# A change to a kernel

A Trainium2 kernel in raw Bass. Each change is traced through the code before it is run; then its result is given, and at the end why.

## The inputs

From the reference program:

~~~python
kernel_name = 'mk_vit_tower_d2_tok_img768_r4_514183'
~~~

The reference program's inputs, by name, type and shape:

~~~text
x: float32 [16, 3, 96, 96]
L0_tok_W_proj: float32 [192, 768]
L0_tok_b_proj: float32 [192]
L0_attn_w_qkv: float32 [192, 576]
L0_attn_w_out: float32 [192, 192]
L0_attn_b_out: float32 [192]
L0_attn_ln_g: float32 [192]
L0_attn_ln_b: float32 [192]
L0_ffn_phi: float32 [192, 64, 1]
L0_ffn_scale: float32 [1]
L0_ffn_w1: float32 [64, 192, 768]
L0_ffn_b1: float32 [64, 768]
L0_ffn_w2: float32 [64, 768, 192]
L0_ffn_b2: float32 [64, 192]
L1_attn_in_proj_w: float32 [384, 192]
L1_attn_x_proj_w: float32 [44, 192]
L1_attn_dt_proj_w: float32 [192, 12]
L1_attn_dt_proj_b: float32 [192]
L1_attn_A_log: float32 [192, 16]
L1_attn_D_param: float32 [192]
L1_attn_out_proj_w: float32 [192, 384]
L1_attn_conv_x_w: float32 [192, 1, 4]
L1_attn_conv_z_w: float32 [192, 1, 4]
L1_ffn_ln_gamma: float32 [192]
L1_ffn_ln_beta: float32 [192]
L1_ffn_router_w: float32 [192, 8]
L1_ffn_w1: float32 [8, 192, 768]
L1_ffn_w2: float32 [8, 768, 192]
~~~

## The kernel

This version passes the check below. Parts that the changes do not touch are left out, as marked.

~~~python
import numpy as np
import concourse.bass as bass
from concourse import mybir
from contextlib import ExitStack
B, L, D = 16, 36, 192
T = B * L
PD = 768
H = D // 2
NH, HD = 12, 16
NE, FF = 64, 768
NS, DTR, TAPS = 16, 12, 4
NX, TOPK = 8, 2
LN_EPS = 1e-5
LOG1P_MAX = 0.125
LOG1P = (0.15590593948099316, -0.2454479896579373, 0.3331359025735257, -0.4999969678046037, 0.9999999925054689)
RSQRT_GUESS = float(0x5F3759DF)
PAIR = 2 * L
NT = T // PAIR
KP = PD // 128
QUAD = 4
NQ = NE // QUAD
RING = 4
ROUNDS = NQ // RING
NFT = 3
KF = FF // 128
HALF = B // 2
TH = HALF * L
CC = D // 64
XD = DTR + 2 * NS
NG = 4
TT = 5
TP = TT * 128
LAST = T - (TT - 1) * 128
C_ID, C_HEAD, C_VM, C_BM, C_IOTA = 0, 128, 134, 326, 328
C_W = 336
W_QKV, W_OUT, W_PHI, W_RT, W_PHIS = 0, 3 * D, 4 * D, 4 * D + NE, 4 * D + NE + NX
W_W = 4 * D + NE + NX
R_BP, R_LG, R_LB, R_FG, R_FB = range(5)
K_CX, K_CZ, K_D, K_DT, K_AL, K_SC = 0, 12, 24, 27, 30, 78
K_W = 79
S_IN, S_XP, S_DT, S_OUT = 0, 768, 1032, 1416
S_W = S_OUT + 2 * CC * D
def build_tower(nc, patches, w_patch, consts, half_w, rows, cols, b1t, b2n, scan_w, w1q, w2q, f1, f2, out):
    fp32 = mybir.dt.float32
    ALU = mybir.AluOpType
    ACT = mybir.ActivationFunctionType
    AX = mybir.AxisListType.X
    ds = bass.ds
    MULT, ADD, SUB, MAX = ALU.mult, ALU.add, ALU.subtract, ALU.max
    ctx = ExitStack()
    with ctx:
        def sb(name, shape, dt=fp32):
            return ctx.enter_context(nc.sbuf_tensor(name, shape, dt))
        def sem(name):
            return ctx.enter_context(nc.semaphore(name))
# ... lines 56 to 59 left out
        cst = sb("cst", [128, C_W])
        ident = cst[:, C_ID:C_ID + 128]
# ... lines 62 to 66 left out
        hA = sb("hA", [PAIR, NT, D])
        ones = sb("ones", [128, 128])
        phin = sb("phin", [128, 2, NE])
        bn = sb("bn", [128, NT, 6])
        mv = sb("mv", [128, NT, 2])
        rs = [sb(f"rs{k}", [128, 64]) for k in range(5)]
        mxs = sb("mxs", [128, 4, NH])
        ar = sb("ar", [128, 10264])
        pat = ring[3][:, 0:KP * T].rearrange("p (k t) -> p k t", k=KP)
        wpa = ring[3][:, KP * T:KP * (T + D)].rearrange("p (k d) -> p k d", k=KP)
        def view(first, end, pattern=None, rows_=128, **kw):
            v = ar[0:rows_, first:end]
            return v.rearrange(pattern, **kw) if pattern else v
        xn = view(0, 1536, "p (t d) -> p t d", rows_=PAIR, t=NT)
        ysn = view(0, 1536, "p (t d) -> p t d", t=NT)
        xT = view(1536, 2688, "p (k t) -> p k t", k=2)
        TQ = T + 28
# ... lines 84 to 89 left out
        vbd = [view(8152 + 384 * n, 8536 + 384 * n, "p (b d) -> p b d", b=2) for n in range(2)]
        osb = view(8920, 9112)
        oT = view(9112, 10264, "p (k t) -> p k t", k=2)
        XS = view(1536, 4608, "p (a c e b) -> p a c e b", a=NE // 2, c=3, e=2)
        Lc = view(4608, 5120, "p (t n) -> p t n", rows_=PAIR, t=NT)
        Ld = view(5120, 5696, "p (b m) -> p b m", rows_=NE, b=B)
        cbd = view(5696, 6720, "p (t b n) -> p t b n", rows_=PAIR, t=NT, b=2)
        dbd = view(6720, 7744, "p (t b n) -> p t b n", rows_=PAIR, t=NT, b=2)
        cT = view(9216, 9792, "p (t m) -> p t m", t=NT)
        XSq = [view(9792 + 192 * n, 9984 + 192 * n, "p (a c m) -> p a c m", a=2, c=3) for n in range(2)]
        hs = [view(7680 + 384 * n, 8064 + 384 * n) for n in range(2)]
        hb = view(8448, 8832, "p (t g b) -> p t g b", t=NFT, g=8)
        hg = view(8832, 9216, "p (t g b) -> p t g b", t=NFT, g=8)
        ysb = view(5696, 5696 + RING * D, "p (s d) -> p s d", s=RING)
# ... lines 104 to 109 left out
        def slot1(n, p=128):
            o1[0] += n
            return ring[1][0:p, o1[0] - n:o1[0]]
# ... lines 113 to 126 left out
        GW = NG * TH
# ... lines 128 to 139 left out
        ps = [ctx.enter_context(nc.psum_tensor(f"ps{k}", [128, 512], fp32)) for k in range(8)]
# ... lines 141 to 150 left out
        (dve_step, act_step, pool_step, embedded, xn_ready, x_turned, xT_ready) = map(sem, (
            "dve_step", "act_step", "pool_step", "embedded", "xn_ready", "x_turned", "xT_ready"))
# ... lines 153 to 172 left out
            "down_done", "expert_added"))
        ys_dram = nc.dram_tensor("ys_dram", (NE, B, D), fp32, kind="Internal").ap()
        NUNIT = (NS // NG) * CC
        PADS = 8
        COMB = (0, 1, 4, 5)
        SO = (0, 1, 2, 6, 7)
        block = ctx.enter_context(nc.Block())
        @block.sync
        def _(sp_):
            for k in range(3):
                sp_.dma_start(wpa[:, 2 * k:2 * k + 2, :], w_patch[:, 2 * k:2 * k + 2, :]).then_inc(patch_loaded[k], 16)
                sp_.dma_start(pat[:, 2 * k:2 * k + 2, :], patches[:, 2 * k:2 * k + 2, :]).then_inc(patch_loaded[k], 16)
            sp_.dma_start(row[:, :, :], rows).then_inc(row_loaded, 16)
# ... lines 186 to 189 left out
            def load_quad(s, quad):
                sp_.dma_start(ring[s][:, 0:W1N], w1q[quad, :, :]).then_inc(w1_loaded[s], 16)
                sp_.dma_start(ring[s][:, W1N:2 * W1N], w2q[quad, :, :]).then_inc(w2_loaded[s], 16)
            def store_ys(s, quad):
                sp_.wait_ge(ys_ready, quad + 1)
                for q in range(QUAD):
                    p0 = 32 * q + B * (q % 2)
                    sp_.dma_start(ys_dram[ds(QUAD * quad + q, 1), :, :].rearrange("a b d -> (a b) d"), ysb[p0:p0 + B, s, :]).then_inc(ys_stored[s], 16)
            def load_ys(n0, n1):
                for s in range(RING):
                    sp_.wait_ge(ys_stored[s], 16 * n1 // RING)
                for odd in range(2):
                    sp_.dma_start(ysn[64 * odd + n0:64 * odd + n1, :, :], ys_dram[n0:n1, odd:B:2, :]).then_inc(ys_moved, 16)
# ... lines 203 to 225 left out
            for t in range(NT):
                a, end = PAIR * t, PAIR * (t + 1)
                while a < end:
                    m = min(end, (a // 128 + 1) * 128) - a
                    sp_.dma_start(hB[a % 128:a % 128 + m, a // 128, :], hA[a - PAIR * t:a - PAIR * t + m, t, :]).then_inc(resid_moved, 16)
                    a += m
                    n += 1
# ... lines 233 to 242 left out
        NMOVE = 0
# ... lines 244 to 248 left out
        YMOVE = 4
        @block.gpsimd
        def _(gp):
            gp.memset(ones[:, :], 1.0).then_inc(padded, 1)
            gp.wait_ge(padded, 1)
            for first, end, value in ((1536, 3896, 1.0), (9112, 10264, 1.0), (5048, 5912, 0.0), (5912, 6776, 1.0), (7640, 8152, 1.0), (8152, 8920, 0.0)):
                gp.memset(ar[96:128, first:end], value).then_inc(padded, 1)
            gp.wait_ge(padded, PADS - 1)
            gp.memset(qT[0:H, :, T:TQ], 0.0).then_inc(padded, 1)
# ... lines 258 to 260 left out
            def pool_link(ins):
                nonlocal steps
                ins.then_inc(pool_step, 1)
                steps += 1
                gp.wait_ge(pool_step, steps)
            def add_attention(g):
                two = slice(2 * g, 2 * g + 2)
                gp.wait_ge(an_ready, g + 1)
                pool_link(nc.gpsimd.tensor_tensor(xn[:, two, :], xn[:, two, :], row[0:PAIR, R_LG:R_LG + 1, :].to_broadcast([PAIR, 2, D]), MULT))
                pool_link(nc.gpsimd.tensor_tensor(xn[:, two, :], xn[:, two, :], row[0:PAIR, R_LB:R_LB + 1, :].to_broadcast([PAIR, 2, D]), ADD))
                nc.gpsimd.tensor_tensor(hA[:, two, :], hA[:, two, :], xn[:, two, :], ADD).then_inc(h1_ready, 1)
            gp.wait_ge(qk_saved, 8)
            for t in range(NT):
                if t == 6:
                    add_attention(0)
                if t >= 1:
                    gp.wait_ge(scores_done, t)
                for g in range(2):
                    ins = nc.gpsimd.tensor_tensor(
                        kbd[0:H, g, :, :],
                        kT[:, g:g + 1, PAIR * t:PAIR * (t + 1)].to_broadcast([H, 6, PAIR]),
                        cst[0:H, C_HEAD:C_HEAD + 6].rearrange("p (h a) -> p h a", a=1).to_broadcast([H, 6, PAIR]), MULT)
                ins.then_inc(kbd_ready, 1)
            for g in range(1, NT // 2):
                add_attention(g)
            gp.wait_ge(lc_done, 1)
            gp.memset(XS[:, :, :, :, :], 0.0).then_inc(xs_zero, 1)
            gp.wait_ge(xs_ready, 4)
            gp.tensor_copy(XSq[0], XS[:, 0:2, :, :, :].rearrange("p a c e b -> p a c (e b)")).then_inc(xsq_ready, 1)
            gp.tensor_copy(XSq[1], XS[:, 2:4, :, :, :].rearrange("p a c e b -> p a c (e b)")).then_inc(xsq_ready, 1)
            with gp.Fori(0, (NQ - 2) // 2) as r:
                for s in range(2):
                    gp.wait_ge(h_done, 2 * r + s + 1)
                    gp.tensor_copy(XSq[s], XS[:, ds(4 * r + (4 + 2 * s), 2), :, :, :].rearrange("p a c e b -> p a c (e b)")).then_inc(xsq_ready, 1)
            gp.wait_ge(xsq_ready, NQ)
            gp.memset(ar[96:128, 1536:2688], 1.0).then_inc(xT_padded, 1)
            for n in range(2 * NS):
                if n in (0, 30):
# ... lines 299 to 324 left out
        def _(act):
            A = nc.scalar.activation
            act.dma_start(cst[:, :], consts).then_inc(cst_loaded, 16)
            def save_turned(n0, tiles):
                for t in tiles:
                    act.wait_ge(x_turned, n0 + t + 1)
                    A(xT[0:H, :, PAIR * t:PAIR * (t + 1)], ps[t][0:H, 0:2 * PAIR].rearrange("p (k t) -> p k t", k=2), ACT.Copy).then_inc(xT_ready, 1)
            def triple(t):
                if t >= 2:
                    act.wait_ge(v_done, t - 1)
                for k in range(2):
                    ins = A(xR[t % 2][0:H, k, :, :, :], xT[0:H, k, PAIR * t:PAIR * (t + 1)].rearrange("p (b a l) -> p b a l", b=2, a=1).to_broadcast([H, 2, 3, L]), ACT.Copy)
                ins.then_inc(xR_ready, 1)
            act.wait_ge(padded, PADS)
            for half in range(2):
                save_turned(0, range(4 * half, 4 * half + 4))
                for c in (0, 2):
                    n = 4 * half + c
                    act.wait_ge(qk_done, n + 1)
                    A((qT if c < 2 else kT)[0:H, c % 2, half * TH:(half + 1) * TH], ps[n][0:H, 0:TH], ACT.Copy).then_inc(qk_saved, 1)
            act.wait_ge(xT_ready, NT)
            triple(0)
            for i in range(NT + 2):
                if 1 <= i <= NT:
                    t = i - 1
                    act.wait_ge(p_turned, t + 1)
                    if t >= 1:
                        act.wait_ge(av_done, t)
                    A(pT[0:3 * L], ps[2][0:3 * L, :].rearrange("p (g t) -> p g t", g=4), ACT.Copy).then_inc(pT_ready, 1)
                if i + 1 < NT:
                    triple(i + 1)
                if i < NT:
                    act.wait_ge(shifted, i + 1)
                    A(prob[i % 2], prob[i % 2], ACT.Exp, scale=HD ** -0.5).then_inc(exp_done, 1)
                if 2 <= i < NT + 2:
                    t = i - 2
                    act.wait_ge(o_turned, t + 1)
                    A(oT[0:H, :, PAIR * t:PAIR * (t + 1)].rearrange("p k (b l) -> p k b l", b=2),
                      ps[5][0:H, 0:256].rearrange("p (k b l) -> p k b l", k=2, b=2)[:, :, :, 0:L], ACT.Copy).then_inc(oT_ready, 1)
            save_turned(NT, range(NT))
            act.wait_ge(sm_shift, 1)
            A(Ld, Ld, ACT.Exp).then_inc(sm_exp, 1)
            act.wait_ge(sm_shift, 2)
            A(Lc, Lc, ACT.Exp).then_inc(sm_exp, 1)
            act.wait_ge(xs_zero, 1)
            for n, (p0, p1, bank, c, e) in enumerate(((0, 128, 0, 0, 0), (0, 64, 1, 1, 0), (64, 128, 1, 1, 1), (0, 128, 2, 2, 1))):
                act.wait_ge(xs_done, 4)
                A(XS[p0:p1, :, c, e, :].rearrange("p a b -> p b a"), ps[bank][p0:p1, :].rearrange("p (b a) -> p b a", b=B), ACT.Copy).then_inc(xs_ready, 1)
            for n in range(2):
                act.wait_ge(c_turned, n + 1)
                A(cT[:, 4 * n:4 * n + 4, :], ps[6 + n][:, 0:4 * PAIR].rearrange("p (t m) -> p t m", t=4), ACT.Copy).then_inc(cT_ready, 1)
            with act.Fori(0, ROUNDS) as r:
                for s in range(RING):
                    act.wait_ge(h_done, RING * r + s + 1)
                    A(hs[s % 2], ps[s % 2][:, 0:NFT * 128], ACT.Copy).then_inc(h_saved, 1)
                    act.wait_ge(b1_added, RING * r + s + 1)
                    A(hg, hb, ACT.Gelu).then_inc(gelu_done, 1)
            save_turned(2 * NT, range(NT))
            A(negA, col[:, K_AL:K_AL + CC * NS], ACT.Exp).then_inc(act_step, 1)
            for c in range(CC):
                act.wait_ge(in_done, CC + c + 1)
                A(zr[:, c, :, :], ps[CC + c][:, 0:TH].rearrange("p (b l) -> p b l", b=HALF), ACT.Copy).then_inc(z_saved, 1)
            for c in range(CC):
                act.wait_ge(conv_ready, c + 1)
                A(u[:, c, :, :], u[:, c, :, :], ACT.Silu).then_inc(u_ready, 1)
            act.wait_ge(xd_done, 1)
            A(xd, ps[6][0:2 * XD, 0:TH], ACT.Copy).then_inc(xd_saved, 1)
            act.wait_ge(sp_t, 1)
            A(sp[1], sp[0], ACT.Abs).then_inc(sp_act, 1)
            act.wait_ge(sp_act, 1)
            A(sp[1], sp[1], ACT.Exp, scale=-1.0).then_inc(sp_act, 1)
            act.wait_ge(sp_act, 2)
            A(delta, sp[1], ACT.Ln, bias=1.0).then_inc(sp_act, 1)
            bc = [0]
            def save_bc(upto):
                while bc[0] < upto:
                    n = bc[0]
                    act.wait_ge(bc_done, n + 1)
                    A((Bb if n % 2 == 0 else Cb)[:, n // 2, :], ps[6 + n % 2][:, 0:TH], ACT.Copy).then_inc(bc_saved, 1)
                    bc[0] += 1
            act.wait_ge(dA_zeroed, 2)
# ... lines 406 to 421 left out
            for half in range(2):
                p0 = 64 * half
                A(ybd[p0:p0 + 64, CC:2 * CC, half * TH:(half + 1) * TH], zc[p0:p0 + 64, :, :, :].rearrange("p c b l -> p c (b l)"), ACT.Silu).then_inc(z_ready, 1)
            for t in range(TT):
                act.wait_ge(tk_turned, t + 1)
                A(tkT[0:H, :, 128 * t:128 * (t + 1)], ps[t][0:H, 0:256].rearrange("p (k t) -> p k t", k=2), ACT.Copy).then_inc(tkT_ready, 1)
            act.wait_ge(rt_shift, 1)
            A(rt[1], rt[0], ACT.Exp).then_inc(rt_exp, 1)
            with act.Fori(0, NX // 2) as r:
                for s in range(2):
# ... lines 432 to 436 left out
        def _(dve):
            V = nc.vector
            chain = [0]
            def link(ins):
                ins.then_inc(dve_step, 1)
                chain[0] += 1
                dve.wait_ge(dve_step, chain[0])
            def rsqrt(p, n, first=0):
                z, t, y = (rs[k][0:p, first:first + n] for k in (0, 4, 3))
                link(V.tensor_scalar(y.bitcast(mybir.dt.int32), z.bitcast(mybir.dt.int32), -0.5, RSQRT_GUESS, MULT, ADD))
                for _ in range(3):
                    link(V.tensor_tensor(t, y, y, MULT))
                    link(V.scalar_tensor_tensor(out=t, in0=t, scalar=-0.5, in1=z, op0=MULT, op1=MULT))
                    link(V.scalar_tensor_tensor(out=y, in0=t, scalar=1.5, in1=y, op0=ADD, op1=MULT))
            def statistics(x, p, t0, n):
                for t in range(n):
                    ins = V.bn_stats(bn[0:p, t0 + t, :], x[:, t, :])
                link(ins)
                for t in range(n):
                    ins = V.bn_aggr(mv[0:p, t0 + t, :], bn[0:p, t0 + t, :])
                link(ins)
            def deviations(x, p, t0, n):
                statistics(x, p, t0, n)
                link(V.tensor_scalar(rs[0][0:p, t0:t0 + n], mv[0:p, t0:t0 + n, 1], LN_EPS, None, ADD))
                rsqrt(p, n, t0)
            def deviations_twice(x, p, t0, n, first, scale, op, value):
                statistics(x, p, t0, n)
                var, z, r = mv[0:p, t0:t0 + n, 1], rs[0][0:p, first:first + n], rs[4][0:p, first:first + n]
                link(V.tensor_scalar(z, var, LN_EPS, None, ADD))
                link(V.reciprocal(r, z))
                link(V.scalar_tensor_tensor(out=r, in0=r, scalar=scale, in1=var, op0=MULT, op1=MULT))
                link(V.tensor_scalar(rs[0][0:p, first + n:first + 2 * n], r, value, None, op))
                rsqrt(p, 2 * n, first)
            def normalise(dst, x, p, t0, n, first=None):
                first = t0 if first is None else first
                for t in range(n):
                    yield V.tensor_scalar(dst[:, t, :], x[:, t, :], mv[0:p, t0 + t, 0:1], rs[3][0:p, first + t:first + t + 1], SUB, MULT)
            def norm_in_halves(produce):
                n = NT // 2
                for half in range(2):
                    four = slice(half * n, (half + 1) * n)
                    produce(half)
                    deviations(hA[:, four, :], PAIR, half * n, n)
                    for ins in normalise(xn[:, four, :], hA[:, four, :], PAIR, half * n, n):
                        ins.then_inc(xn_ready, 1)
            def rowof(k, p, n):
                return row[0:p, k:k + 1, :].to_broadcast([p, n, D])
            dve.wait_ge(row_loaded, 16)
            def embedding(half):
                for t in range(4 * half, 4 * half + 4):
                    dve.wait_ge(embedded, t + 1)
                    ins = V.tensor_tensor(hA[:, t, :], ps[t][0:PAIR, 0:D], row[0:PAIR, R_BP, :], ADD)
                link(ins)
            norm_in_halves(embedding)
            dve.wait_ge(hw_loaded, 16)
            phi = hw[:, :, W_PHI:W_PHI + NE]
            V.tensor_tensor(phin[:, :, :], phi, phi, MULT).then_inc(phi_sq, 1)
            dve.wait_ge(padded, PADS)
            for half in range(2):
                for c in (1, 3):
                    n = 4 * half + c
                    dve.wait_ge(qk_done, n + 1)
                    V.tensor_copy((qT if c < 2 else kT)[0:H, c % 2, half * TH:(half + 1) * TH], ps[n][0:H, 0:TH]).then_inc(qk_saved, 1)
            for i in range(NT + 4):
                if i < NT:
                    dve.wait_ge(v_done, i + 1)
                    if i >= 2:
                        dve.wait_ge(av_done, i - 1)
                    V.tensor_tensor(vbd[i % 2][0:3 * L], ps[3][0:3 * L, 0:2 * D].rearrange("p (b d) -> p b d", b=2),
                                    cst[0:3 * L, C_VM:C_VM + D].rearrange("p (a d) -> p a d", a=1).to_broadcast([3 * L, 2, D]), MULT).then_inc(vbd_ready, 1)
                    dve.wait_ge(scores_done, i + 1)
                    s3 = ps[i % 2][:, 0:NH * L].rearrange("p (h k) -> p h k", h=NH)
                    link(V.tensor_reduce(mxs[:, 0, :], s3, AX, MAX))
                    if i >= 2:
                        dve.wait_ge(p_turned, i - 1)
                    V.tensor_tensor(prob[i % 2], s3, mxs[:, 0, :].rearrange("p (h a) -> p h a", a=1).to_broadcast([128, NH, L]), SUB).then_inc(shifted, 1)
                if i == 1:
                    dve.wait_ge(phi_sum, 1)
# ... lines 515 to 517 left out
                    link(V.tensor_scalar(rs[3][:, 0:NE], rs[3][:, 0:NE], col[:, K_SC:K_SC + 1], None, MULT))
                    V.tensor_tensor(phin[:, :, :], phi, rs[3][:, 0:NE].rearrange("p (a n) -> p a n", a=1).to_broadcast([128, 2, NE]), MULT).then_inc(phi_ready, 1)
                g = (i - 4) // 2
                if 1 <= i <= NT:
# ... lines 522 to 525 left out
                    V.tensor_tensor(osb.rearrange("p (h d) -> p h d", h=NH), ps[4][:, 0:D].rearrange("p (h d) -> p h d", h=NH),
                                    mxs[:, 2 + t % 2, :].rearrange("p (h a) -> p h a", a=1).to_broadcast([128, NH, HD]), MULT).then_inc(o_ready, 1)
                if i >= 4 and i % 2 == 0:
                    dve.wait_ge(y_done, 2 * g + 2)
                    y2 = ps[6 + g % 2][0:PAIR, 0:2 * D].rearrange("p (t d) -> p t d", t=2)
                    deviations(y2, PAIR, 2 * g, 2)
                    for ins in normalise(xn[:, 2 * g:2 * g + 2, :], y2, PAIR, 2 * g, 2):
                        pass
                    ins.then_inc(an_ready, 1)
                if i < NT:
                    dve.wait_ge(exp_done, i + 1)
                    link(V.tensor_reduce(mxs[:, 1, :], prob[i % 2], AX, ADD))
                    link(V.reciprocal(mxs[:, 2 + i % 2, :], mxs[:, 1, :]))
                if i >= 5 and i % 2 == 1:
                    dve.wait_ge(h1_ready, g + 1)
                    h2t, first = hA[:, 2 * g:2 * g + 2, :], NT + 4 * g
                    deviations_twice(h2t, PAIR, 2 * g, 2, first, float(D), MAX, 1e-24)
                    both = rs[3][0:PAIR, first:first + 2]
                    link(V.tensor_tensor(both, rs[3][0:PAIR, first + 2:first + 4], both, MULT))
                    for ins in normalise(xn[:, 2 * g:2 * g + 2, :], h2t, PAIR, 2 * g, 2, first=first):
                        ins.then_inc(xn_ready, 1)
            dve.wait_ge(ld_done, 2)
            mxd, smd = rs[0][0:NE, 0:B], rs[1][0:NE, 0:B]
            for half in range(2):
                bs = slice(half * HALF, (half + 1) * HALF)
                l3 = ps[half][0:NE, 0:TH].rearrange("p (b m) -> p b m", b=HALF)
                link(V.tensor_reduce(mxd[:, bs], l3, AX, MAX))
                ins = V.tensor_tensor(Ld[:, bs, :], l3, mxd[:, bs].rearrange("p (b a) -> p b a", a=1).to_broadcast([NE, HALF, L]), SUB)
            ins.then_inc(sm_shift, 1)
            dve.wait_ge(lc_done, 1)
            mxc, smc = rs[2][0:PAIR, 0:NT], rs[3][0:PAIR, 0:NT]
            l3 = ps[2][0:PAIR, :].rearrange("p (t n) -> p t n", t=NT)
            link(V.tensor_reduce(mxc, l3, AX, MAX))
            V.tensor_tensor(Lc, l3, mxc.rearrange("p (t a) -> p t a", a=1).to_broadcast([PAIR, NT, NE]), SUB).then_inc(sm_shift, 1)
            dve.wait_ge(sm_exp, 1)
            link(V.tensor_reduce(smd, Ld, AX, ADD))
            link(V.reciprocal(smd, smd))
            V.tensor_tensor(Ld, Ld, smd.rearrange("p (b a) -> p b a", a=1).to_broadcast([NE, B, L]), MULT).then_inc(d_ready, 1)
            dve.wait_ge(d_turned, 1)
            for b in range(2):
                ins = V.tensor_scalar(dbd[:, :, b, :], ps[3][0:PAIR, :].rearrange("p (t n) -> p t n", t=NT), cst[0:PAIR, C_BM + b:C_BM + b + 1], None, MULT)
            ins.then_inc(dbd_ready, 1)
            dve.wait_ge(sm_exp, 2)
            link(V.tensor_reduce(smc, Lc, AX, ADD))
            link(V.reciprocal(smc, smc))
            link(V.tensor_tensor(Lc, Lc, smc.rearrange("p (t a) -> p t a", a=1).to_broadcast([PAIR, NT, NE]), MULT))
            for b in range(2):
                ins = V.tensor_scalar(cbd[:, :, b, :], Lc, cst[0:PAIR, C_BM + b:C_BM + b + 1], None, MULT)
            ins.then_inc(c_ready, 1)
            dve.wait_ge(bias_loaded, 32)
            dve.wait_ge(cT_ready, 2)
            def quad_steps(r):
                for s in range(RING):
                    dve.wait_ge(h_turned, RING * r + s + 1)
                    V.tensor_tensor(hb.rearrange("p t g b -> p (t g) b"), ps[2 + s % 2][:, 0:NFT * 128].rearrange("p (g b) -> p g b", b=B),
                                    b1[:, ds(RING * r + s, 1), :, :].rearrange("p a t g -> p (a t g)").rearrange("p (g a) -> p g a", a=1).to_broadcast([128, NFT * 8, B]), ADD).then_inc(b1_added, 1)
                    dve.wait_ge(ys_done, RING * r + s + 1)
                    if not (isinstance(r, int) and r == 0):
                        dve.wait_ge(ys_stored[s], 16 * QUAD * r)
                    V.tensor_copy(ysb[:, s, :], ps[4 + s % 2][:, 0:D]).then_inc(ys_ready, 1)
# ... lines 586 to 588 left out
            def combined(half):
                for k in range(2 * half, 2 * half + 2):
                    dve.wait_ge(comb_done, k + 1)
                    ins = V.tensor_tensor(hA[:, 2 * k:2 * k + 2, :], ps[COMB[k]][0:PAIR, 0:2 * D].rearrange("p (t d) -> p t d", t=2), hA[:, 2 * k:2 * k + 2, :], ADD)
                ins.then_inc(hA_ready, 1)
                dve.wait_ge(hA_ready, half + 1)
            norm_in_halves(combined)
            dve.wait_ge(act_step, 1)
            V.tensor_scalar(negA, negA, -1.0, None, MULT).then_inc(negA_ready, 1)
            for c in range(CC):
                dve.wait_ge(in_done, c + 1)
# ... lines 600 to 603 left out
                link(V.scalar_tensor_tensor(out=u[:, c, :, 0:L - 1], in0=src[:, :, 1:L], scalar=w[2], in1=u[:, c, :, 0:L - 1], op0=MULT, op1=ADD))
                V.scalar_tensor_tensor(out=u[:, c, :, 0:L - 2], in0=src[:, :, 2:L], scalar=w[3], in1=u[:, c, :, 0:L - 2], op0=MULT, op1=ADD).then_inc(conv_ready, 1)
            for c in range(CC):
                dve.wait_ge(dt_done, c + 1)
# ... lines 608 to 616 left out
            link(V.copy_predicated(delta, du.bitcast(mybir.dt.uint32), sp[2]))
            V.scalar_tensor_tensor(out=delta, in0=sp[0], scalar=0.0, in1=delta, op0=MAX, op1=ADD).then_inc(delta_ready, 1)
            dve.wait_ge(delta_ready, 1)
            dve.wait_ge(u_ready, CC)
            link(V.tensor_tensor(du, delta, u.rearrange("p c b l -> p c (b l)"), MULT))
            for k in range(NUNIT):
# ... lines 623 to 625 left out
                dve.wait_ge(dA_ready, k + 1)
                V.tensor_tensor_scan(hst[k % 2], dA[k % 2], dBu[k % 2], 0.0, MULT, ADD).then_inc(scan_done, 1)
                dve.wait_ge(scan_done, k + 1)
                if k >= 2:
# ... lines 630 to 653 left out
            link(V.tensor_tensor(tk, tk, rowof(R_FG, 128, TT), MULT))
            V.tensor_tensor(tk, tk, rowof(R_FB, 128, TT), ADD).then_inc(tk_ready, 1)
            dve.wait_ge(logit_done, 1)
            lg = ps[5][:, 0:TT * NX].rearrange("p (t e) -> p t e", t=TT)
            m5, s5 = mxs[:, 0, 0:TT], mxs[:, 1, 0:TT]
            def wide(x, n=NX):
                return x.rearrange("p (t a) -> p t a", a=1).to_broadcast([128, TT, n])
            link(V.tensor_reduce(m5, lg, AX, MAX))
            V.tensor_tensor(rt[0], lg, wide(m5), SUB).then_inc(rt_shift, 1)
            dve.wait_ge(rt_exp, 1)
            link(V.tensor_reduce(s5, rt[1], AX, ADD))
# ... lines 665 to 683 left out
            with dve.Fori(0, NX // 2) as r:
                for s in range(2):
                    for t in range(TT):
                        p = 128 if t < TT - 1 else LAST
                        dve.wait_ge(down_done, 2 * TT * r + (TT * s + t + 1))
                        V.scalar_tensor_tensor(out=hB[0:p, t, :], in0=ps[3 + t][0:p, 0:D], scalar=gates[0:p, t, ds(2 * r + s, 1)], in1=hB[0:p, t, :],
                                               op0=MULT, op1=ADD).then_inc(expert_added, 1)
        @block.tensor
        def _(pe):
            mm, tr = nc.tensor.matmul, nc.tensor.transpose
            for k in range(KP):
                if k % 2 == 0:
                    pe.wait_ge(patch_loaded[k // 2], 32)
                for t in range(NT):
                    ins = mm(ps[t][0:PAIR, 0:D], pat[:, k, PAIR * t:PAIR * (t + 1)], wpa[:, k, :], start=(k == 0), stop=(k == KP - 1))
                    if k == KP - 1:
                        ins.then_inc(embedded, 1)
            def turn_tokens(n0, tiles=range(NT)):
                for t in tiles:
                    pe.wait_ge(xn_ready, n0 + t + 1)
                    for k in range(2):
                        ins = tr(ps[t][0:H, k * PAIR:(k + 1) * PAIR], xn[:, t, k * H:(k + 1) * H], ident[0:PAIR, 0:PAIR])
                    ins.then_inc(x_turned, 1)
# ... lines 707 to 709 left out
            for half in range(2):
                turn_tokens(0, range(4 * half, 4 * half + 4))
                pe.wait_ge(xT_ready, 4 * half + 4)
                for c in range(4):
                    for k in range(2):
# ... lines 715 to 721 left out
            for i in range(NT + 3):
                if i >= 3:
# ... lines 724 to 727 left out
                    if t >= 4 and t % 2 == 0:
                        pe.wait_ge(an_ready, t // 2 - 1)
                    for k in range(2):
                        ins = mm(ps[6 + t // 2 % 2][0:PAIR, t % 2 * D:(t % 2 + 1) * D], oT[:, k, PAIR * t:PAIR * (t + 1)], hw[:, k, W_OUT:W_OUT + D], start=(k == 0), stop=(k == 1))
# ... lines 732 to 748 left out
                if i < NT:
# ... lines 750 to 752 left out
                    for b in range(2):
                        t0 = PAIR * i + L * b
                        for g in range(2):
                            ins = mm(ps[i % 2][64 * b:64 * b + 64, g * 6 * L:(g + 1) * 6 * L], qT[:, g, t0:t0 + 64], kbd[:, g, :, b * L:(b + 1) * L], start=True, stop=True)
                    ins.then_inc(scores_done, 1)
                if 1 <= i <= NT:
                    t = i - 1
# ... lines 760 to 769 left out
                    pe.wait_ge(o_ready, t + 1)
                    if t >= 1:
                        pe.wait_ge(oT_ready, t)
                    for k in range(2):
                        ins = tr(ps[5][0:H, k * 128:(k + 1) * 128], osb[:, k * H:(k + 1) * H], ident)
                    ins.then_inc(o_turned, 1)
            turn_tokens(NT)
            pe.wait_ge(xT_ready, 2 * NT)
            for half in range(2):
                for k in range(2):
                    ins = mm(ps[half][0:NE, 0:TH], phin[:, k, :], xT[:, k, half * TH:(half + 1) * TH], start=(k == 0), stop=(k == 1))
                ins.then_inc(ld_done, 1)
            for t in range(NT):
                for k in range(2):
                    ins = mm(ps[2][0:PAIR, t * NE:(t + 1) * NE], xT[:, k, PAIR * t:PAIR * (t + 1)], phin[:, k, :], start=(k == 0), stop=(k == 1))
            ins.then_inc(lc_done, 1)
            pe.wait_ge(d_ready, 1)
            for t in range(NT):
                ins = tr(ps[3][0:PAIR, t * NE:(t + 1) * NE], Ld[:, 2 * t:2 * t + 2, :].rearrange("p b m -> p (b m)"), ident[0:NE, 0:NE])
            ins.then_inc(d_turned, 1)
            pe.wait_ge(dbd_ready, 1)
            for bank, p0, m, d0, e in ((0, 0, 128, 0, 0), (1, 0, 64, 128, 0), (1, 64, 64, 0, 1), (2, 0, 128, 64, 1)):
                for t in range(NT):
                    ins = mm(ps[bank][p0:p0 + m, t * NE:(t + 1) * NE], xn[:, t, d0:d0 + m], dbd[:, t, :, e:NE:2], start=True, stop=True)
                ins.then_inc(xs_done, 1)
            pe.wait_ge(c_ready, 1)
            for t in range(NT):
                ins = tr(ps[6 + t // 4][:, (t % 4) * PAIR:(t % 4 + 1) * PAIR], cbd[:, t, :, :].rearrange("p b n -> p (b n)"), ident[0:PAIR, 0:PAIR])
                if t % 4 == 3:
                    ins.then_inc(c_turned, 1)
            pe.wait_ge(cT_ready, 2)
            with pe.Fori(0, ROUNDS) as r:
                for s in range(RING):
                    pe.wait_ge(w1_loaded[s], 16 * r + 16)
                    pe.wait_ge(xsq_ready, RING * r + s + 1)
                    for c in range(3):
                        for j in range(4):
                            a, fh = j // 2, j % 2
# ... lines 808 to 817 left out
                            for q in range(QUAD):
                                a = q // 2
                                g0 = 4 * a + 2 * fh
                                ins = mm(ps[4 + s % 2][32 * q:32 * q + 32, 0:D], hg[:, t, g0:g0 + 2, :].rearrange("p g b -> p (g b)"), w2s[s][:, q, fh * NFT + t, :],
                                         start=(fh == 0 and t == 0), stop=(fh == 1 and t == NFT - 1))
                    ins.then_inc(ys_done, 1)
            pe.wait_ge(ys_moved, 16 * YMOVE)
            for t in range(NT):
                dst = ps[COMB[t // 2]][0:PAIR, (t % 2) * D:(t % 2 + 1) * D]
                mm(dst, cT[:, t, :], b2[:, :], start=True, stop=False)
                ins = mm(dst, cT[:, t, :], ysn[:, t, :], start=False, stop=True)
                if t % 2:
                    ins.then_inc(comb_done, 1)
            turn_tokens(2 * NT)
            pe.wait_ge(xT_padded, 1)
            pe.wait_ge(xT_ready, 3 * NT)
            pe.wait_ge(scan_w_loaded, 16)
            for c in range(2 * CC):
# ... lines 836 to 844 left out
            for c in range(CC):
                mm(ps[c][:, 0:TH], w_dt[:, c, :], xd, start=True, stop=True).then_inc(dt_done, 1)
            def spread(n):
                if n == 0:
                    pe.wait_ge(sel_ready, 1)
                if n >= 2:
                    pe.wait_ge(bc_saved, n - 1)
                mm(ps[6 + n % 2][:, 0:TH], sel[n], xd, start=True, stop=True).then_inc(bc_done, 1)
            sent = 0
            for k in range(NUNIT + 1):
# ... lines 855 to 892 left out
            def up(s, rnd, e):
                pe.wait_ge(f1_loaded[s], 16 * rnd + 16)
                for n in range(12):
                    f, half = n // 2, n % 2
                    if not (isinstance(e, int) and e == 0 and n < 3):
                        pe.wait_ge(silu_done, 12 * e + (n - 2))
                    for k in range(2):
                        ins = mm(ps[n % 3][:, 0:TH], f1s[s][:, k, f * 128:(f + 1) * 128], tkT[:, k, half * TH:(half + 1) * TH], start=(k == 0), stop=(k == 1))
                    ins.then_inc(up_done, 1)
# ... lines 902 to 923 left out
def layouts(x, L0_tok_W_proj, L0_tok_b_proj, L0_attn_w_qkv, L0_attn_w_out, L0_attn_b_out, L0_attn_ln_g, L0_attn_ln_b,
# ... lines 925 to 928 left out
    C = np.ascontiguousarray
    def halves(w, row=None):
        out = np.zeros((128, 2, w.shape[1]), f4)
        out[0:H] = w.reshape(2, H, -1).transpose(1, 0, 2)
        if row is not None:
            out[H, 1] = row
        return out
# ... lines 936 to 946 left out
    def by_channel(w):
        w = w.reshape(CC, 64, -1).transpose(1, 0, 2).reshape(64, -1)
        return np.concatenate([w, w])
# ... lines 950 to 957 left out
    for half in range(2):
# ... lines 959 to 970 left out
def kernel(**inputs):
    import concourse.bacc as bacc
    from concourse.bass_utils import run_bass_kernel_spmd
    nc = bacc.Bacc("TRN2", target_bir_lowering=False, num_devices=1)
    arrays = layouts(**{k: np.asarray(v) for k, v in inputs.items()})
    names = {k: f"in_{k}_dram" for k in arrays}
    args = {k: nc.dram_tensor(names[k], a.shape, mybir.dt.from_np(a.dtype), kind="ExternalInput").ap() for k, a in arrays.items()}
    out = nc.dram_tensor("out_dram", (T, D), mybir.dt.float32, kind="ExternalOutput").ap()
    build_tower(nc, out=out, **args)
    r = run_bass_kernel_spmd(nc, [{names[k]: a for k, a in arrays.items()}], core_ids=[0])
    return r.results[0]["out_dram"].reshape(B, L, D)
~~~

## The check

Each version is built for the chip and then run in the instruction-level simulator with its race detector on. The run must end, and the outputs must be finite and agree with the reference within bounds. A version can fail by a data race, a semaphore race, a deadlock, NaN or inf, wrong values, a read of memory that it has not written, or a refusal by the build. The simulator fills memory that was never written with NaN and refuses most reads of bytes that still belong to an earlier tile.

## Change 1, to the kernel above

~~~diff
--- before.py
+++ after.py
@@ -93,8 +93,8 @@
         XS = view(1536, 4608, "p (a c e b) -> p a c e b", a=NE // 2, c=3, e=2)
         Lc = view(4608, 5120, "p (t n) -> p t n", rows_=PAIR, t=NT)
         Ld = view(5120, 5696, "p (b m) -> p b m", rows_=NE, b=B)
-        cbd = view(5696, 6720, "p (t b n) -> p t b n", rows_=PAIR, t=NT, b=2)
-        dbd = view(6720, 7744, "p (t b n) -> p t b n", rows_=PAIR, t=NT, b=2)
+        cbd = view(6464, 7488, "p (t b n) -> p t b n", rows_=PAIR, t=NT, b=2)
+        dbd = view(8192, 9216, "p (t b n) -> p t b n", rows_=PAIR, t=NT, b=2)
         cT = view(9216, 9792, "p (t m) -> p t m", t=NT)
         XSq = [view(9792 + 192 * n, 9984 + 192 * n, "p (a c m) -> p a c m", a=2, c=3) for n in range(2)]
         hs = [view(7680 + 384 * n, 8064 + 384 * n) for n in range(2)]
@@ -176,6 +176,12 @@
         PADS = 8
         COMB = (0, 1, 4, 5)
         SO = (0, 1, 2, 6, 7)
+        XS_BANKS = ((4, 5, 6), (7, 0, 1))
+        XS_PARTS = ((0, 0, 128, 0, 0), (1, 0, 64, 128, 0), (1, 64, 64, 0, 1), (2, 0, 128, 64, 1))
+        def slot_inputs(half, n):
+            c, p0, m, _, e = XS_PARTS[n]
+            bs = slice(half * HALF, (half + 1) * HALF)
+            return (XS[p0:p0 + m, :, c, e, bs].rearrange("p a b -> p b a"), ps[XS_BANKS[half][c]][p0:p0 + m, half * 4 * NE:(half + 1) * 4 * NE].rearrange("p (b a) -> p b a", b=HALF))
         block = ctx.enter_context(nc.Block())
         @block.sync
         def _(sp_):
@@ -281,11 +287,14 @@
                         kT[:, g:g + 1, PAIR * t:PAIR * (t + 1)].to_broadcast([H, 6, PAIR]),
                         cst[0:H, C_HEAD:C_HEAD + 6].rearrange("p (h a) -> p h a", a=1).to_broadcast([H, 6, PAIR]), MULT)
                 ins.then_inc(kbd_ready, 1)
-            for g in range(1, NT // 2):
+            for g in range(1, NT // 2 - 1):
                 add_attention(g)
-            gp.wait_ge(lc_done, 1)
-            gp.memset(XS[:, :, :, :, :], 0.0).then_inc(xs_zero, 1)
-            gp.wait_ge(xs_ready, 4)
+            gp.wait_ge(scores_done, NT)
+            gp.wait_ge(h1_ready, 3)
+            gp.memset(ar[:, 2688:4608], 0.0).then_inc(xs_zero, 1)
+            gp.wait_ge(lc_done, 2)
+            gp.memset(ar[:, 1536:2688], 0.0).then_inc(xs_zero, 1)
+            gp.wait_ge(xs_ready, 8)
             gp.tensor_copy(XSq[0], XS[:, 0:2, :, :, :].rearrange("p a c e b -> p a c (e b)")).then_inc(xsq_ready, 1)
             gp.tensor_copy(XSq[1], XS[:, 2:4, :, :, :].rearrange("p a c e b -> p a c (e b)")).then_inc(xsq_ready, 1)
             with gp.Fori(0, (NQ - 2) // 2) as r:
@@ -362,23 +371,30 @@
                     A(oT[0:H, :, PAIR * t:PAIR * (t + 1)].rearrange("p k (b l) -> p k b l", b=2),
                       ps[5][0:H, 0:256].rearrange("p (k b l) -> p k b l", k=2, b=2)[:, :, :, 0:L], ACT.Copy).then_inc(oT_ready, 1)
             save_turned(NT, range(NT))
-            act.wait_ge(sm_shift, 1)
-            A(Ld, Ld, ACT.Exp).then_inc(sm_exp, 1)
-            act.wait_ge(sm_shift, 2)
+            for half in range(2):
+                act.wait_ge(sm_shift, half + 1)
+                bs = slice(half * HALF, (half + 1) * HALF)
+                A(Ld[:, bs, :], Ld[:, bs, :], ACT.Exp).then_inc(sm_exp, 1)
+            act.wait_ge(xs_zero, 2)
+            for half in range(2):
+                for n in (0, 1):
+                    act.wait_ge(xs_done, 4 * half + n + 1)
+                    dst, src = slot_inputs(half, n)
+                    A(dst, src, ACT.Copy).then_inc(xs_ready, 1)
+            act.wait_ge(sm_shift, 3)
             A(Lc, Lc, ACT.Exp).then_inc(sm_exp, 1)
-            act.wait_ge(xs_zero, 1)
-            for n, (p0, p1, bank, c, e) in enumerate(((0, 128, 0, 0, 0), (0, 64, 1, 1, 0), (64, 128, 1, 1, 1), (0, 128, 2, 2, 1))):
-                act.wait_ge(xs_done, 4)
-                A(XS[p0:p1, :, c, e, :].rearrange("p a b -> p b a"), ps[bank][p0:p1, :].rearrange("p (b a) -> p b a", b=B), ACT.Copy).then_inc(xs_ready, 1)
-            for n in range(2):
-                act.wait_ge(c_turned, n + 1)
-                A(cT[:, 4 * n:4 * n + 4, :], ps[6 + n][:, 0:4 * PAIR].rearrange("p (t m) -> p t m", t=4), ACT.Copy).then_inc(cT_ready, 1)
-            with act.Fori(0, ROUNDS) as r:
+            def hidden(r):
                 for s in range(RING):
                     act.wait_ge(h_done, RING * r + s + 1)
                     A(hs[s % 2], ps[s % 2][:, 0:NFT * 128], ACT.Copy).then_inc(h_saved, 1)
                     act.wait_ge(b1_added, RING * r + s + 1)
                     A(hg, hb, ACT.Gelu).then_inc(gelu_done, 1)
+            hidden(0)
+            for n in range(2):
+                act.wait_ge(c_turned, n + 1)
+                A(cT[:, 4 * n:4 * n + 4, :], ps[6 + n][:, 0:4 * PAIR].rearrange("p (t m) -> p t m", t=4), ACT.Copy).then_inc(cT_ready, 1)
+            with act.Fori(1, ROUNDS) as r:
+                hidden(r)
             save_turned(2 * NT, range(NT))
             A(negA, col[:, K_AL:K_AL + CC * NS], ACT.Exp).then_inc(act_step, 1)
             for c in range(CC):
@@ -491,13 +507,21 @@
             dve.wait_ge(hw_loaded, 16)
             phi = hw[:, :, W_PHI:W_PHI + NE]
             V.tensor_tensor(phin[:, :, :], phi, phi, MULT).then_inc(phi_sq, 1)
+            def unit_rows(t0, n):
+                dve.wait_ge(h1_ready, min((t0 + n) // 2, 3))
+                first = NT + 2 * t0
+                deviations_twice(hA[:, t0:t0 + n, :], PAIR, t0, n, first, float(D), MAX, 1e-24)
+                both = rs[3][0:PAIR, first:first + n]
+                link(V.tensor_tensor(both, rs[3][0:PAIR, first + n:first + 2 * n], both, MULT))
+                for ins in normalise(xn[:, t0:t0 + n, :], hA[:, t0:t0 + n, :], PAIR, t0, n, first=first):
+                    ins.then_inc(xn_ready, 1)
             dve.wait_ge(padded, PADS)
             for half in range(2):
                 for c in (1, 3):
                     n = 4 * half + c
                     dve.wait_ge(qk_done, n + 1)
                     V.tensor_copy((qT if c < 2 else kT)[0:H, c % 2, half * TH:(half + 1) * TH], ps[n][0:H, 0:TH]).then_inc(qk_saved, 1)
-            for i in range(NT + 4):
+            for i in range(NT + 3):
                 if i < NT:
                     dve.wait_ge(v_done, i + 1)
                     if i >= 2:
@@ -536,36 +560,51 @@
                     dve.wait_ge(exp_done, i + 1)
                     link(V.tensor_reduce(mxs[:, 1, :], prob[i % 2], AX, ADD))
                     link(V.reciprocal(mxs[:, 2 + i % 2, :], mxs[:, 1, :]))
-                if i >= 5 and i % 2 == 1:
-                    dve.wait_ge(h1_ready, g + 1)
-                    h2t, first = hA[:, 2 * g:2 * g + 2, :], NT + 4 * g
-                    deviations_twice(h2t, PAIR, 2 * g, 2, first, float(D), MAX, 1e-24)
-                    both = rs[3][0:PAIR, first:first + 2]
-                    link(V.tensor_tensor(both, rs[3][0:PAIR, first + 2:first + 4], both, MULT))
-                    for ins in normalise(xn[:, 2 * g:2 * g + 2, :], h2t, PAIR, 2 * g, 2, first=first):
-                        ins.then_inc(xn_ready, 1)
-            dve.wait_ge(ld_done, 2)
+                if i >= 7 and i % 2 == 1:
+                    unit_rows(i - 7, 2)
+            two = slice(NT - 2, NT)
+            dve.wait_ge(an_ready, NT // 2)
+            link(V.tensor_tensor(xn[:, two, :], xn[:, two, :], rowof(R_LG, PAIR, 2), MULT))
+            link(V.tensor_tensor(xn[:, two, :], xn[:, two, :], rowof(R_LB, PAIR, 2), ADD))
+            link(V.tensor_tensor(hA[:, two, :], hA[:, two, :], xn[:, two, :], ADD))
+            unit_rows(NT // 2, NT // 2)
             mxd, smd = rs[0][0:NE, 0:B], rs[1][0:NE, 0:B]
-            for half in range(2):
+            def dispatch_shift(half):
+                dve.wait_ge(ld_done, half + 1)
                 bs = slice(half * HALF, (half + 1) * HALF)
                 l3 = ps[half][0:NE, 0:TH].rearrange("p (b m) -> p b m", b=HALF)
                 link(V.tensor_reduce(mxd[:, bs], l3, AX, MAX))
-                ins = V.tensor_tensor(Ld[:, bs, :], l3, mxd[:, bs].rearrange("p (b a) -> p b a", a=1).to_broadcast([NE, HALF, L]), SUB)
-            ins.then_inc(sm_shift, 1)
-            dve.wait_ge(lc_done, 1)
+                V.tensor_tensor(Ld[:, bs, :], l3, mxd[:, bs].rearrange("p (b a) -> p b a", a=1).to_broadcast([NE, HALF, L]), SUB).then_inc(sm_shift, 1)
+            def dispatch_divide(half):
+                dve.wait_ge(sm_exp, half + 1)
+                bs = slice(half * HALF, (half + 1) * HALF)
+                link(V.tensor_reduce(smd[:, bs], Ld[:, bs, :], AX, ADD))
+                link(V.reciprocal(smd[:, bs], smd[:, bs]))
+                V.tensor_tensor(Ld[:, bs, :], Ld[:, bs, :], smd[:, bs].rearrange("p (b a) -> p b a", a=1).to_broadcast([NE, HALF, L]), MULT).then_inc(d_ready, 1)
+            def dispatch_save(half):
+                dve.wait_ge(d_turned, half + 1)
+                ts = slice(4 * half, 4 * half + 4)
+                for b in range(2):
+                    ins = V.tensor_scalar(dbd[:, ts, b, :], ps[3][0:PAIR, 4 * half * NE:4 * (half + 1) * NE].rearrange("p (t n) -> p t n", t=4), cst[0:PAIR, C_BM + b:C_BM + b + 1], None, MULT)
+                ins.then_inc(dbd_ready, 1)
+            dispatch_shift(0)
+            dispatch_divide(0)
+            dispatch_shift(1)
+            dispatch_save(0)
+            dispatch_divide(1)
+            dispatch_save(1)
             mxc, smc = rs[2][0:PAIR, 0:NT], rs[3][0:PAIR, 0:NT]
             l3 = ps[2][0:PAIR, :].rearrange("p (t n) -> p t n", t=NT)
+            dve.wait_ge(lc_done, 2)
             link(V.tensor_reduce(mxc, l3, AX, MAX))
             V.tensor_tensor(Lc, l3, mxc.rearrange("p (t a) -> p t a", a=1).to_broadcast([PAIR, NT, NE]), SUB).then_inc(sm_shift, 1)
-            dve.wait_ge(sm_exp, 1)
-            link(V.tensor_reduce(smd, Ld, AX, ADD))
-            link(V.reciprocal(smd, smd))
-            V.tensor_tensor(Ld, Ld, smd.rearrange("p (b a) -> p b a", a=1).to_broadcast([NE, B, L]), MULT).then_inc(d_ready, 1)
-            dve.wait_ge(d_turned, 1)
-            for b in range(2):
-                ins = V.tensor_scalar(dbd[:, :, b, :], ps[3][0:PAIR, :].rearrange("p (t n) -> p t n", t=NT), cst[0:PAIR, C_BM + b:C_BM + b + 1], None, MULT)
-            ins.then_inc(dbd_ready, 1)
-            dve.wait_ge(sm_exp, 2)
+            dve.wait_ge(xs_zero, 2)
+            for half in range(2):
+                for n in (2, 3):
+                    dve.wait_ge(xs_done, 4 * half + n + 1)
+                    dst, src = slot_inputs(half, n)
+                    V.tensor_copy(dst, src).then_inc(xs_ready, 1)
+            dve.wait_ge(sm_exp, 3)
             link(V.tensor_reduce(smc, Lc, AX, ADD))
             link(V.reciprocal(smc, smc))
             link(V.tensor_tensor(Lc, Lc, smc.rearrange("p (t a) -> p t a", a=1).to_broadcast([PAIR, NT, NE]), MULT))
@@ -573,7 +612,6 @@
                 ins = V.tensor_scalar(cbd[:, :, b, :], Lc, cst[0:PAIR, C_BM + b:C_BM + b + 1], None, MULT)
             ins.then_inc(c_ready, 1)
             dve.wait_ge(bias_loaded, 32)
-            dve.wait_ge(cT_ready, 2)
             def quad_steps(r):
                 for s in range(RING):
                     dve.wait_ge(h_turned, RING * r + s + 1)
@@ -773,32 +811,39 @@
                     for k in range(2):
                         ins = tr(ps[5][0:H, k * 128:(k + 1) * 128], osb[:, k * H:(k + 1) * H], ident)
                     ins.then_inc(o_turned, 1)
-            turn_tokens(NT)
-            pe.wait_ge(xT_ready, 2 * NT)
-            for half in range(2):
+            def slot_logits(half):
+                turn_tokens(NT, range(4 * half, 4 * half + 4))
+                pe.wait_ge(xT_ready, NT + 4 * half + 4)
                 for k in range(2):
                     ins = mm(ps[half][0:NE, 0:TH], phin[:, k, :], xT[:, k, half * TH:(half + 1) * TH], start=(k == 0), stop=(k == 1))
                 ins.then_inc(ld_done, 1)
-            for t in range(NT):
-                for k in range(2):
-                    ins = mm(ps[2][0:PAIR, t * NE:(t + 1) * NE], xT[:, k, PAIR * t:PAIR * (t + 1)], phin[:, k, :], start=(k == 0), stop=(k == 1))
-            ins.then_inc(lc_done, 1)
-            pe.wait_ge(d_ready, 1)
-            for t in range(NT):
-                ins = tr(ps[3][0:PAIR, t * NE:(t + 1) * NE], Ld[:, 2 * t:2 * t + 2, :].rearrange("p b m -> p (b m)"), ident[0:NE, 0:NE])
-            ins.then_inc(d_turned, 1)
-            pe.wait_ge(dbd_ready, 1)
-            for bank, p0, m, d0, e in ((0, 0, 128, 0, 0), (1, 0, 64, 128, 0), (1, 64, 64, 0, 1), (2, 0, 128, 64, 1)):
-                for t in range(NT):
-                    ins = mm(ps[bank][p0:p0 + m, t * NE:(t + 1) * NE], xn[:, t, d0:d0 + m], dbd[:, t, :, e:NE:2], start=True, stop=True)
-                ins.then_inc(xs_done, 1)
-            pe.wait_ge(c_ready, 1)
-            for t in range(NT):
-                ins = tr(ps[6 + t // 4][:, (t % 4) * PAIR:(t % 4 + 1) * PAIR], cbd[:, t, :, :].rearrange("p b n -> p (b n)"), ident[0:PAIR, 0:PAIR])
-                if t % 4 == 3:
-                    ins.then_inc(c_turned, 1)
-            pe.wait_ge(cT_ready, 2)
-            with pe.Fori(0, ROUNDS) as r:
+            def token_logits(half):
+                for t in range(4 * half, 4 * half + 4):
+                    for k in range(2):
+                        ins = mm(ps[2][0:PAIR, t * NE:(t + 1) * NE], xT[:, k, PAIR * t:PAIR * (t + 1)], phin[:, k, :], start=(k == 0), stop=(k == 1))
+                ins.then_inc(lc_done, 1)
+            def turn_dispatch(half):
+                pe.wait_ge(d_ready, half + 1)
+                for t in range(4 * half, 4 * half + 4):
+                    ins = tr(ps[3][0:PAIR, t * NE:(t + 1) * NE], Ld[:, 2 * t:2 * t + 2, :].rearrange("p b m -> p (b m)"), ident[0:NE, 0:NE])
+                ins.then_inc(d_turned, 1)
+            def dispatch(half):
+                pe.wait_ge(dbd_ready, half + 1)
+                for c, p0, m, d0, e in XS_PARTS:
+                    for t in range(4 * half, 4 * half + 4):
+                        ins = mm(ps[XS_BANKS[half][c]][p0:p0 + m, t * NE:(t + 1) * NE], xn[:, t, d0:d0 + m], dbd[:, t, :, e:NE:2], start=True, stop=True)
+                    ins.then_inc(xs_done, 1)
+            slot_logits(0)
+            token_logits(0)
+            slot_logits(1)
+            turn_dispatch(0)
+            token_logits(1)
+            dispatch(0)
+            turn_dispatch(1)
+            dispatch(1)
+            pe.wait_ge(sm_shift, 3)
+            pe.wait_ge(xs_ready, 8)
+            def experts(r):
                 for s in range(RING):
                     pe.wait_ge(w1_loaded[s], 16 * r + 16)
                     pe.wait_ge(xsq_ready, RING * r + s + 1)
@@ -821,6 +866,15 @@
                                 ins = mm(ps[4 + s % 2][32 * q:32 * q + 32, 0:D], hg[:, t, g0:g0 + 2, :].rearrange("p g b -> p (g b)"), w2s[s][:, q, fh * NFT + t, :],
                                          start=(fh == 0 and t == 0), stop=(fh == 1 and t == NFT - 1))
                     ins.then_inc(ys_done, 1)
+            experts(0)
+            pe.wait_ge(c_ready, 1)
+            for t in range(NT):
+                ins = tr(ps[6 + t // 4][:, (t % 4) * PAIR:(t % 4 + 1) * PAIR], cbd[:, t, :, :].rearrange("p b n -> p (b n)"), ident[0:PAIR, 0:PAIR])
+                if t % 4 == 3:
+                    ins.then_inc(c_turned, 1)
+            with pe.Fori(1, ROUNDS) as r:
+                experts(r)
+            pe.wait_ge(cT_ready, 2)
             pe.wait_ge(ys_moved, 16 * YMOVE)
             for t in range(NT):
                 dst = ps[COMB[t // 2]][0:PAIR, (t % 2) * D:(t % 2 + 1) * D]
~~~

### Trace

1. Hunks in order.
 - Views: `cbd` moves to 6464:7488 and `dbd` to 8192:9216 of `ar`.
 - Helpers: `XS_BANKS`, `XS_PARTS`, `slot_inputs(half, n)`.
 - Pool: `add_attention(3)` dropped; the XS memset becomes two (2688:4608 after `scores_done` 8 and `h1_ready` 3; 1536:2688 after `lc_done` 2); `xs_ready` waited at 8.
 - ACT: Exp of Ld by halves; XS copies n=0,1 per half; Lc Exp after `sm_shift` 3; round 0 unrolled; cT copies after it.
 - DVE: `unit_rows`; loop shortened to NT+3; pair 3's attention add; dispatch softmax in halves; XS copies n=2,3; the `cT_ready` wait removed.
 - PE: logits, transposes and dispatch by halves on banks 4,5,6 / 7,0,1; round 0 unrolled; cbd transposes after it; `cT_ready` waited before the combine.

2. Moved views. By the pad memsets and sizes, the attention layout is: xT 1536:2688, qT 2688:3896, kT to 5048, kbd to 5912, xR to 6776, prob to 7640, pT to 8152, vbd to 8920, osb to 9112, oT to 10264. The view lines for qT to pT are left out, but the memset bounds fit these sizes.
 `dbd` covers vbd, osb and oT's first 104 columns. Its first write follows `d_turned` 1, which PE raises after its attention loop, the last reader of all three. `cbd` covers xR's tail and prob, dead by then.
 Does `cbd` meet anything live in round 0? ysb is 5696:6464 and ends where `cbd` starts; hs starts at 7680, after 7488. So ysb may be written before cbd is turned, and DVE's removed `cT_ready` wait has nothing left to guard. `dbd` overlaps hs[1], hb and hg, but their writes follow `h_done` or `h_turned`, after PE's dispatch(1).

3. Pool memsets. 2688:4608 is qT plus part of kT. kT's reader is Pool's own kbd product; qT's is the scores matmul, closed by `scores_done` 8. 4608 is where Lc starts, so DVE's Lc write is not hit. 1536:2688 is xT: its last reader is token_logits(1), whose last matmul raises `lc_done` to 2, and PE matmuls complete in order. ACT and DVE both wait `xs_zero` 2 before writing XS. `xs_ready` gets 4 from ACT and 4 from DVE; both waits ask for all 8, so no subset can satisfy them.

4. DVE tail of attention. At i=7, unit_rows(0,2) waits `h1_ready` 1; at i=9, unit_rows(2,2) waits 2; afterwards unit_rows(4,4) waits min(4,3)=3. Pool supplies 1 at t=6 and 2, 3 after its loop, from `an_ready` 2 (i=6) and 3 (i=8). i runs to 10, so g=3 is normalised at i=10 and `an_ready` reaches 4.
 Pair 3: `dve.wait_ge(an_ready, NT // 2)` covers the xn read; the three operations are linked. Pool works on tiles 4:6 then, DVE on 6:8, disjoint. Scratch: first = 8, 12, 16 with widths 4, 4, 8, so columns 8:24 of 64. `xn_ready` climbs 9..16 in tile order.

5. PE token turning. Tiles 0..3 overwrite banks 0..3 once `xn_ready` reaches 9. DVE's last score read (bank 1) and vbd read (bank 3) at i=7 are issued before unit_rows(0,2). Tile 6 needs `xn_ready` 15, after DVE's y2 reads of banks 6 and 7 at i=8 and 10. Half 0's logits wait `xT_ready` 12, so ACT has left banks 0..3; half 1's wait 16.

6. Cycle check. DVE shift(0) needs `ld_done` 1. divide(0) needs `sm_exp` 1, for which ACT must finish all eight saves; these need turns 4..7, which need only `xn_ready` 16, already given. PE then reaches turn_dispatch(0) on `d_ready` 1, token_logits(1), dispatch(0) on `dbd_ready` 1 (save(0), after shift(1)).
 divide(1) needs `sm_exp` 2, which ACT issues before its `xs_zero` wait. `d_ready` 2, `d_turned` 2, `dbd_ready` 2, dispatch(1) follow. DVE's Lc shift needs `lc_done` 2, then gives `sm_shift` 3; the copies reach `xs_ready` 8; ACT gives `sm_exp` 3. No loop closes.

7. Banks in dispatch. Bank 3: turn_dispatch(1) waits `d_ready` 2, and save(0)'s read of bank 3 precedes divide(1) on DVE. Banks 0 and 1: dispatch(1) waits `dbd_ready` 2, after both shifts on DVE. Bank 2: experts wait `sm_shift` 3, the increment on the subtraction that reads it. Banks 4..7: `xT_ready` 16 ends ACT's reads, and `xs_ready` 8 protects them before experts and cbd turns.

8. Does bank 5 collide? ACT's n=1 waits `xs_done` 2 and reads ps[5][0:64], while PE may write n=2 to ps[5][64:128]; DVE's n=2 read may also overlap ACT's n=1. Half 1 does the same on bank 0. The old ACT loop waited for all four parts. The Trainium skill's PSUM page puts collisions per bank and 32-partition quadrant, and states that different quadrants of one bank run clean. 0:64 is quadrants 0,1 and 64:128 is 2,3, with no shared byte. It closes by that rule; a checker counting whole banks would object.

9. Values. Tile t writes 64 columns (b of 2, a of 32) at 64t. Half h reads columns 256h:256h+256 as 8 batches by 32 and writes XS[..., 8h:8h+8]. The parts (c, p0, m, d0, e) equal the former ones. Softmax by batch half is exact, since the dispatch maximum and sum run over L within a batch. Bank 2's two halves are complete groups, so a later start clears bits but no data.

10. Unrolled round 0. ACT's hidden(0) and PE's experts(0) use integer counts 1..4; the loops then run r=1..3 with RING*r+s+1 = 5..16. Part of the experts body is left out. cbd turns use banks 6 and 7, which the printed expert lines do not touch; `c_ready` comes before DVE's quad_steps, so PE is not stuck. ACT takes cT after its fourth gelu, and PE's experts(0) needs nothing later. cT (9216:9792) lies between hg and XSq. The combine waits `cT_ready` 2.

11. New operands: DVE and ACT read fp32 PSUM and write SBUF at partition 0 or 64; Pool touches only SBUF. These are legal by the engine tables.

12. Forecast: no unordered access, cycle or index fault follows from the printed lines. The riskiest access is ACT reading ps[5][0:64] beside PE's write to ps[5][64:128], closed by the disjoint quadrants in `XS_PARTS`. A pass is the likelier end; a bank-level conflict is the main alternative.

Verdict before the run: it passes the check (chance of passing: 77 in 100).

### Result

The version passed the check.

## Why change 1 passed

A near version failed with a data race:

~~~text
RaceCondition: Single-core race (core 0)
READ(ar) without proper synchronization with prior op WRITE(ar) which is DVE instruction #229, but this READ is only synchronized with DVE instructions through #228.
Prior Instruction I-1446 : DVE TensorScalarPtr wait:S[dve_step]>=150 out=[dt.float32@ar_set+1152:[[10264, 72], [1, 192]]] in=[dt.float32@ps7_set:[[512, 72], [1, 192]], dt.float32@mv_set+12:[[16, 72], [1, 1]], dt.float32@rs3_set+6:[[64, 72], [1, 1]]] op0=AluOpType.subtract reverse0=False op1=AluOpType.mult reverse1=False apply_transpose=False is_tensor_scalar_addr=False is_scalar_tensor_tensor=False is_tensor_tensor_scan=False negate_second_output=False 
[cut]
~~~

From that version to this one:

~~~diff
--- before.py
+++ after.py
@@ -177,9 +177,10 @@
         COMB = (0, 1, 4, 5)
         SO = (0, 1, 2, 6, 7)
+        XS_BANKS = ((4, 5, 6), (7, 0, 1))
         XS_PARTS = ((0, 0, 128, 0, 0), (1, 0, 64, 128, 0), (1, 64, 64, 0, 1), (2, 0, 128, 64, 1))
         def slot_inputs(half, n):
             c, p0, m, _, e = XS_PARTS[n]
             bs = slice(half * HALF, (half + 1) * HALF)
-            return (XS[p0:p0 + m, :, c, e, bs].rearrange("p a b -> p b a"), ps[4 + c][p0:p0 + m, half * 4 * NE:(half + 1) * 4 * NE].rearrange("p (b a) -> p b a", b=HALF))
+            return (XS[p0:p0 + m, :, c, e, bs].rearrange("p a b -> p b a"), ps[XS_BANKS[half][c]][p0:p0 + m, half * 4 * NE:(half + 1) * 4 * NE].rearrange("p (b a) -> p b a", b=HALF))
         block = ctx.enter_context(nc.Block())
         @block.sync
@@ -563,4 +564,5 @@
                     unit_rows(i - 7, 2)
             two = slice(NT - 2, NT)
+            dve.wait_ge(an_ready, NT // 2)
             link(V.tensor_tensor(xn[:, two, :], xn[:, two, :], rowof(R_LG, PAIR, 2), MULT))
             link(V.tensor_tensor(xn[:, two, :], xn[:, two, :], rowof(R_LB, PAIR, 2), ADD))
@@ -830,5 +832,5 @@
                 for c, p0, m, d0, e in XS_PARTS:
                     for t in range(4 * half, 4 * half + 4):
-                        ins = mm(ps[4 + c][p0:p0 + m, t * NE:(t + 1) * NE], xn[:, t, d0:d0 + m], dbd[:, t, :, e:NE:2], start=True, stop=True)
+                        ins = mm(ps[XS_BANKS[half][c]][p0:p0 + m, t * NE:(t + 1) * NE], xn[:, t, d0:d0 + m], dbd[:, t, :, e:NE:2], start=True, stop=True)
                     ins.then_inc(xs_done, 1)
             slot_logits(0)
~~~

The weakest place is pair 3, tiles 6 and 7, whose attention add moves from Pool to DVE. In the kernel before the change Pool read those tiles behind `gp.wait_ge(an_ready, g + 1)`. Once DVE both writes and reads `xn`, that wait is gone, and `dve.wait_ge(an_ready, NT // 2)` replaces it.

The near version lacks that line. It also dispatches both halves into banks 4..6, which this message, on `ar`, does not concern. Its message names a DVE write at `ar_set+1152` (6 × 192, tile 6) from `ps7_set` with `mv_set+12`: this is `normalise` at i=10, g=3, in which only the last instruction carries `an_ready`. The read is synchronized through #228, while the write is #229. The reading instruction is cut from the message; by the printed code it is the `R_LG` multiply over `xn[:, two, :]`, the first reader of tile 6 after that write.

The deciding rule comes from the message: program order on one engine does not order the read. The VectorE page agrees, since DRAIN does not make a same-engine read-after-write safe. With the line, the fourth `an_ready` increment, on tile 7's write, must arrive first, and the checker accepts that for tile 6 too. The near version on a chip: not run. The page measured stale data in the tail of the immediately preceding write and says one intervening op removes it, so harm there is unclear.

The trace in hindsight. The forecast was right. Step 4 decided it: `an_ready` reaches 4 at i=10 and the added wait "covers the xn read", exactly the line the near version lacks. Recounted: `first` is 8, 12, 16 with widths 4, 4, 8, and `xn_ready` climbs 9..16. No step's conclusion is false, but step 2 overstates two extents: `dbd` begins at 8192, so vbd's first 40 columns (8152:8192) lie outside it, and `cbd` ends at 7488, short of the 7640 that step 2 gives as prob's end. Neither changes the argument. Steps 2 and 3 inferred the qT to pT extents from pad memsets, with those view lines left out; step 10 relied on expert lines partly left out. The pass settles step 8's doubt for the checker: bank 5, and bank 0 in half 1, may be shared across partitions 0:64 and 64:128. The chip: not run; the PSUM page's quadrant rule supports it.

To carry over. When work moves onto the engine that produced its input, check that a wait on the producer's increment still stands before the first read, because the old cross-engine wait leaves with the old code and VectorE program order does not replace it.
